# A change to a kernel

A Trainium2 kernel in raw Bass. Each change is traced through the code before it is run; then its result is given, and at the end why.

## The inputs

From the reference program:

~~~python
kernel_name = 'mk_metaformer_d1_conv_nhwc256_r4_55d271'
~~~

The reference program's inputs, by name, type and shape:

~~~text
x: float32 [1, 16, 128, 64]
L0_conv_ln_g: float32 [64]
L0_conv_ln_b: float32 [64]
L0_conv_Wq: float32 [64, 128]
L0_conv_Wkv: float32 [64, 256]
L0_conv_Wg: float32 [64, 128]
L0_conv_bg: float32 [128]
L0_conv_Wo: float32 [128, 64]
L0_conv_bo: float32 [64]
L0_ffn_Wr: float32 [64, 8]
L0_ffn_br: float32 [8]
L0_ffn_W1: float32 [8, 64, 128]
L0_ffn_b1: float32 [8, 128]
L0_ffn_W2: float32 [8, 128, 64]
L0_ffn_b2: float32 [8, 64]
L0_ffn_gamma: float32 [64]
L0_ffn_beta: float32 [64]
~~~

## The kernel

This version passes the check below. Parts that the changes do not touch are left out, as marked.

~~~python
from contextlib import ExitStack
import concourse.bass as bass
from concourse import mybir
F32 = mybir.dt.float32
F16 = mybir.dt.float16
U32 = mybir.dt.uint32
ALU = mybir.AluOpType
ACT = mybir.ActivationFunctionType
AX = mybir.AxisListType.X
ROWS, TOK, DIM = 16, 128, 64
HEADS, HD = 8, 16
INNER = HEADS * HD
EXPERTS, HID = 8, 128
TOKENS = ROWS * TOK
CHUNK = 4
CHUNKS = ROWS // CHUNK
EPS_OUTER, EPS_LN = 1e-6, 1e-5
CAPACITY = float(-(-TOKENS * 5 // (4 * EXPERTS)))
WSCALE = 64.0
SLOT, STACK = HD, 4 * HD
SHIFT = 3 * HD
QK = HEADS * STACK
STACKS = 2 * QK
VCOLS = 32
V_BUFS = 6
STEPS = ROWS + 9
S1_LATE, Q_LATE, U_LATE, GATED_LATE, OUT_LATE = 2, 3, 4, 5, 6
GROUPS = ((0, 2), (2, 4), (4, 8), (8, 12), (12, 16))
GROUP_LOAD = (0, 0, 1, 2, 2)
LOADS = ((0, 4), (4, 8), (8, 16))
CHUNK_LOAD = (0, 1, 2, 2)
MOMENTS_AT, CENTER_AT, SCALE_AT = (0, 0, 0, 1, 2), (0, 0, 0, 2, 3), (0, 0, 1, 3, 4)
SPLIT_AT, TRANSPOSE_AT = (0, 0, 2, 4, 6), (0, 1, 3, 5, 7)
V_BG, V_BO, V_GAMMA, V_BETA, V_ALL = 0, 128, 192, 256, 320
W_COLS = 4 * INNER
WARM_START, WARM_NORM, WARM_ROUTING = 4, 1, 5
def group_of(s):
    return next(g for g, (first, end) in enumerate(GROUPS) if first <= s < end)
def metaformer_kernel(nc, x, w, vectors, columns, w1, w2, b2, out):
    x_d = x.rearrange("p (s d) -> p s d", d=DIM)
    out_d = out.rearrange("p (s d) -> p s d", d=DIM)
    ctx = ExitStack()
    with ctx:
        def sb(name, shape, dt=F32):
            return ctx.enter_context(nc.sbuf_tensor(name, shape, dt))
        def sem(name):
            return ctx.enter_context(nc.semaphore(name))
# ... lines 48 to 65 left out
        ident = sb("ident", [128, 128])
        ident16 = sb("ident16", [128, 128], F16)
        ones = sb("ones", [128, 128])
        table_warm = sb("table_warm", [TOK, 1])
        neg_half = sb("neg_half", [TOK, ROWS])
        w_hi = sb("w_hi", [2 * DIM, 4 * INNER], F16)
        w_lo = sb("w_lo", [2 * DIM, 4 * INNER], F16)
        stats = sb("stats", [TOK, ROWS, 6])
# ... lines 74 to 83 left out
        q2_t = sb("q2_t", [128, 2, 4, TOK], F16)
# ... lines 85 to 92 left out
        og_t = sb("og_t", [INNER, 2, TOK])
# ... lines 94 to 96 left out
        tn = sb("tn", [TOK, ROWS, DIM])
        tn_split = sb("tn_split", [TOK, ROWS, 2, DIM], F16)
        tn_t = sb("tn_t", [2 * DIM, ROWS, TOK], F16)
        tc = sb("tc", [TOK, ROWS, DIM])
        t_beta = sb("t_beta", [TOK, ROWS, DIM])
# ... lines 102 to 114 left out
        b2_sel = sb("b2_sel", [TOK, DIM])
        w1_sel = sb("w1_sel", [2 * DIM, 2, 2, HID], F16)
        w2_sel = sb("w2_sel", [HID, 2, DIM])
        b1_sel = sb("b1_sel", [HID, 2])
# ... lines 119 to 125 left out
        zn = sb("zn", [TOK, ROWS, DIM])
        zg = sb("zg", [TOK, ROWS, DIM])
        res = sb("res", [TOK, ROWS, DIM])
        B_PROJ, B_TURN, B_S1, B_S2, B_U, B_UT = 0, 1, 2, 4, 6, 7
        single = {b: ctx.enter_context(nc.psum_tensor(f"bank{b}", [128, 512], F32)) for b in (B_PROJ, B_TURN)}
        pairs = {b: ctx.enter_context(nc.psum_tensor(f"banks{b}", [128, 1024], F32)) for b in (B_S1, B_S2)}
        single.update({b: ctx.enter_context(nc.psum_tensor(f"bank{b}", [128, 512], F32)) for b in (B_U, B_UT)})
        bank = [single[i][:, :] if i in single else pairs[i // 2 * 2][:, i % 2 * 512:i % 2 * 512 + 512] for i in range(8)]
        proj_p = bank[B_PROJ][:, :]
        w_p = bank[B_S2][:, :]
        ogt_p = bank[B_TURN][:, 0:TOK]
        tq2_p = bank[B_UT][:, 256:512].bitcast(F16).rearrange("c (p t) -> c p t", p=4)
        s1_p = [bank[B_S1 + a][:, :].rearrange("q (p k) -> q p k", p=4) for a in range(2)]
        s2_p = [bank[B_S2 + a][:, :].rearrange("k (p q) -> k p q", p=4) for a in range(2)]
        s1_both_p = pairs[B_S1][:, :].rearrange("q (a p k) -> q a p k", a=2, p=4)
        s2_both_p = pairs[B_S2][:, :].rearrange("k (a p q) -> k a p q", a=2, p=4)
        u_p = bank[B_U][:, 0:2 * TOK].rearrange("c (a q) -> c a q", a=2)
        ut_p = bank[B_UT][:, 0:2 * TOK].rearrange("q (h c) -> q h c", h=HEADS)
        y_p = bank[B_U][:, 2 * TOK:2 * TOK + DIM]
        x_tp_p = bank[B_TURN][:, 128:384].bitcast(F16).rearrange("c (s t) -> c s t", s=CHUNK)
        tn_tp_p = [bank[B_S1 + c][:, 0:256].bitcast(F16).rearrange("c (s t) -> c s t", s=CHUNK)
                   for c in range(CHUNKS)]
        mean_p = bank[B_TURN][0:DIM, 0:1]
        logits_p = bank[B_PROJ][0:1, 0:EXPERTS]
        shares_p = bank[7][:, 0:2]
        z_p = [bank[c][:, 0:CHUNK * DIM].rearrange("t (s d) -> t s d", s=CHUNK) for c in range(CHUNKS)]
        ld = {n: sem(f"loaded_{n}") for n in ("x0", "x1", "x2", "w", "vectors", "columns", "w1", "w2", "b2")}
        pool_order = sem("pool_order")
        dve_order = sem("dve_order")
        consts = sem("consts")
        ident_ok = sem("ident_ok")
        buffers_ok = sem("buffers_ok")
        fold_ok, w_folded, w_hi_ok, w_lo_ok = sem("fold_ok"), sem("w_folded"), sem("w_hi_ok"), sem("w_lo_ok")
        w1_hi_ok, w1_lo_ok = sem("w1_hi_ok"), sem("w1_lo_ok")
        mv_ok, rstd_ok, centered_ok, xn_ok = sem("mv_ok"), sem("rstd_ok"), sem("centered_ok"), sem("xn_ok")
        x_hi_ok, x_split_ok, x_tp, x_t_ok = sem("x_hi_ok"), sem("x_split_ok"), sem("x_tp"), sem("x_t_ok")
        x_bo_ok = sem("x_bo_ok")
        stats2_ok, mv2_ok, rstd2_ok, tn_ok = sem("stats2_ok"), sem("mv2_ok"), sem("rstd2_ok"), sem("tn_ok")
        tc_ok = sem("tc_ok")
        tn_hi_ok, tn_split_ok, tn_tp, tn_t_ok = sem("tn_hi_ok"), sem("tn_split_ok"), sem("tn_tp"), sem("tn_t_ok")
        proj_done, qkg_ok, proj_copied = sem("proj_done"), sem("qkg_ok"), sem("proj_copied")
        split_ok, gate_ok, tanh_done = sem("split_ok"), sem("gate_ok"), sem("tanh_done")
        stack_turned = [sem("stack_turned_even"), sem("stack_turned_odd")]
        s1_done, max_done = sem("s1_done"), sem("max_done")
        tq2_done, tq2_copied = sem("tq2_done"), sem("tq2_copied")
        s2_done, exp_done = sem("s2_done"), sem("exp_done")
        pv_done, u_copied, ut_done, ut_read = sem("pv_done"), sem("u_copied"), sem("ut_done"), sem("ut_read")
        og_ok, ogt_done, ogt_copied = sem("og_ok"), sem("ogt_done"), sem("ogt_copied")
        wo_done, t_ok = sem("wo_done"), sem("t_ok")
        mean_done, mean_ok, logits_done = sem("mean_done"), sem("mean_ok"), sem("logits_done")
        r_max, r_exp, top_i_ok = sem("r_max"), sem("r_exp"), sem("top_i_ok")
# ... lines 177 to 186 left out
        WIDE = [TOK, CHUNK, DIM]
        def live(s):
            return 0 <= s < ROWS
        def stack_slots(b, q_slot, k_slot):
            return bass.AP(stack, b * STACKS + q_slot * SLOT,
                           [[4 * STACKS, TOK], [QK + (k_slot - q_slot) * SLOT, 2], [STACK, HEADS], [1, HD]])
        def stack_twice(b):
            return bass.AP(stack, b * STACKS, [[4 * STACKS, TOK], [QK + SLOT, 2], [STACK, HEADS], [SLOT, 2], [1, HD]])
        def pair(b, which, p):
            first = which * QK + 2 * STACK * p
            return stack[:, b, first:first + 2 * STACK]
        @block.sync
        def _(sp):
            def load_x(n):
                r = slice(*LOADS[n])
                sp.dma_start(x_all[:, r, :], x_d[:, r, :]).then_inc(ld[f"x{n}"], 16)
            load_x(0)
            sp.wait_ge(ld["x0"], 16)
            load_x(1)
            load_x(2)
            sp.dma_start(columns_in[:, :], columns).then_inc(ld["columns"], 16)
            sp.dma_start(w1_in[:, :, :], w1.rearrange("d (e f) -> d e f", e=EXPERTS)).then_inc(ld["w1"], 16)
            sp.dma_start(w2_in[:, :, :], w2.rearrange("f (e d) -> f e d", e=EXPERTS)).then_inc(ld["w2"], 16)
            sp.dma_start(b2_b[:, :, :], b2.unsqueeze(0).broadcast_to([TOK, EXPERTS, DIM])).then_inc(ld["b2"], 16)
            def turn_stacks(s):
                sp.wait_ge(split_ok, s + 1)
                if s >= 2:
                    sp.wait_ge(stack_turned[s % 2], 16 * (s // 2))
                if s >= 4:
                    sp.wait_ge(s2_done, s - 3)
                sp.dma_start(qk_t[:, s % 4].rearrange("c a p t -> c (a p) t"), stack[:, s % 4, :],
                             transpose=True).then_inc(stack_turned[s % 2], 16)
            sp.wait_ge(buffers_ok, 1)
            for s in range(ROWS):
                turn_stacks(s)
            for c in range(CHUNKS - 1):
                r = slice(c * CHUNK, (c + 1) * CHUNK)
                sp.wait_ge(res_ok[c], 1)
                sp.dma_start(out_d[:, r, :], res[:, r, :]).then_inc(stored, 16)
            sp.wait_ge(stored, 16 * CHUNKS)
        @block.scalar
        def _(act):
            act.dma_start(w_in[:, :], w).then_inc(ld["w"], 16)
            act.wait_ge(consts, 2)
            nc.scalar.activation(table_warm[:, :], neg_half[:, 0:1], ACT.Exp)
            act.dma_start(vectors_b[:, :], vectors.broadcast_to([TOK, V_ALL])).then_inc(ld["vectors"], 16)
            def high_x(c):
                r = slice(*GROUPS[c])
                act.wait_ge(xn_ok, c + 1)
                nc.scalar.activation(x_split[:, r, 0, :], xn[:, r, :], ACT.Identity, bias=ones[:, 0:1]).then_inc(x_hi_ok, 1)
            def copy_x_t(c):
                act.wait_ge(x_tp, c + 1)
                first, end = GROUPS[c]
                nc.scalar.activation(x_t[:, first:end, :], x_tp_p[:, 0:end - first, :], ACT.Copy).then_inc(x_t_ok, 1)
            def projections(s):
                b = s % 4
                act.wait_ge(proj_done, s + 1)
                if s >= 4:
                    act.wait_ge(split_ok, s - 3)
                    act.wait_ge(gate_ok, s - 3)
                    act.wait_ge(tq2_done, s - 3)
                qk = proj_p[:, 0:2 * INNER].rearrange("t (a h c) -> t a h c", a=2, h=HEADS)
                nc.scalar.activation(stack_twice(b), qk.unsqueeze(3).broadcast_to([TOK, 2, HEADS, 2, HD]), ACT.Copy,
                                     scale=1 / WSCALE)
                nc.scalar.activation(qkg[:, b, :], proj_p[:, 0:3 * INNER], ACT.Copy,
                                     scale=1 / WSCALE).then_inc(qkg_ok, 1)
                if s >= V_BUFS:
                    act.wait_ge(pv_done, s - V_BUFS + 1)
                nc.scalar.activation(v_aug[:, s % V_BUFS, :, 0:HD],
                                     proj_p[:, 3 * INNER:4 * INNER].rearrange("t (h c) -> t h c", h=HEADS),
                                     ACT.Copy, scale=1 / WSCALE).then_inc(proj_copied, 1)
            def gates(s):
                b = s % 4
                act.wait_ge(gate_ok, s + 2)
                if s >= 4:
                    act.wait_ge(ut_read, s - 2)
                nc.scalar.activation(th[:, b:b + 2, :], gate[:, b:b + 2, :], ACT.Tanh, scale=0.5).then_inc(tanh_done, 1)
            def probabilities(s):
                act.wait_ge(s2_done, s + 1)
                if s >= 2:
                    act.wait_ge(pv_done, s - 1)
                nc.scalar.activation(prob[:, s % 2], s2_both_p, ACT.Exp, scale=HD ** -0.5).then_inc(exp_done, 1)
            def outputs(s):
                b = s % 2
                act.wait_ge(pv_done, s + 1)
                if s >= 2:
                    act.wait_ge(ut_done, s - 1)
                nc.scalar.activation(u_sb[:, b], u_p, ACT.Copy).then_inc(u_copied, 1)
            def gated(s):
                b = s % 2
                act.wait_ge(ogt_done, s + 1)
                if s >= 2:
                    act.wait_ge(wo_done, s - 1)
                nc.scalar.activation(og_t[:, b, :], ogt_p, ACT.Copy).then_inc(ogt_copied, 1)
            def high_t(c):
                r = slice(c * CHUNK, (c + 1) * CHUNK)
                act.wait_ge(tn_ok, c + 1)
                nc.scalar.activation(tn_split[:, r, 0, :], tn[:, r, :], ACT.Copy).then_inc(tn_hi_ok, 1)
            def copy_tn_t(c):
                act.wait_ge(tn_tp, c + 1)
                nc.scalar.activation(tn_t[:, c * CHUNK:(c + 1) * CHUNK, :], tn_tp_p[c], ACT.Copy).then_inc(tn_t_ok, 1)
            high_x(0)
            act.wait_ge(w_folded, 1)
            nc.scalar.activation(w_hi[:, :], w_p, ACT.Copy, scale=WSCALE).then_inc(w_hi_ok, 1)
            copy_x_t(0)
            for t in range(STEPS):
                for c in range(1, len(GROUPS)):
                    if t == SPLIT_AT[c]:
                        high_x(c)
                for c in range(1, len(GROUPS)):
                    if t == TRANSPOSE_AT[c]:
                        copy_x_t(c)
                if t == 15:
                    high_t(0)
                if t == 19:
                    high_t(1)
                if live(t):
                    projections(t)
                if live(t - U_LATE):
                    outputs(t - U_LATE)
                if live(t - GATED_LATE):
                    gated(t - GATED_LATE)
                if live(t - 2) and t % 2 == 0:
                    gates(t - 2)
                if live(t - Q_LATE):
                    probabilities(t - Q_LATE)
            copy_tn_t(0)
            copy_tn_t(1)
            high_t(2)
            def exponentials(n, src, width):
                act.wait_ge(r_max, n + 1)
                nc.scalar.activation(soft[0:1, n, 0:width], src, ACT.Exp, bias=soft_max[0:1, n:n + 1],
                                     accum_out=soft_sum[0:1, n:n + 1]).then_inc(r_exp, 1)
            high_t(3)
# ... lines 321 to 325 left out
            nc.scalar.activation(table_warm[:, :], neg_half[:, 0:1], ACT.Gelu)
            act.wait_ge(b1_sel_ok, 2)
            for c in range(CHUNKS):
                for j in range(2):
                    n = 2 * c + j
                    act.wait_ge(fc1_done, n + 1)
                    nc.scalar.activation(hid[:, j, c * 512:(c + 1) * 512], bank[n][:, :], ACT.Gelu,
                                         bias=b1_sel[:, j:j + 1], scale=1 / WSCALE).then_inc(gelu_done, 1)
            for c in range(CHUNKS - 1):
                if c < 2:
                    act.wait_ge(zg_pool_ok, c + 1)
                else:
                    act.wait_ge(zg_ok, 1)
                act.wait_ge(rstd3_ok, c + 1)
                for s in range(c * CHUNK, (c + 1) * CHUNK):
                    last = nc.scalar.activation(zn[:, s, :], zg[:, s, :], ACT.Copy, scale=rstd3[:, s:s + 1])
                last.then_inc(zn_ok, 1)
            r = slice((CHUNKS - 1) * CHUNK, ROWS)
            act.wait_ge(res_ok[CHUNKS - 1], 1)
            act.dma_start(out_d[:, r, :], res[:, r, :]).then_inc(stored, 16)
        @block.vector
        def _(dve):
            order = [0]
            def then_next(instruction):
                order[0] += 1
                instruction.then_inc(dve_order, 1)
                dve.wait_ge(dve_order, order[0])
            nc.vector.memset(ones[:, :], 1.0).then_inc(consts, 1)
            nc.vector.memset(neg_half[:, :], -0.5).then_inc(consts, 1)
            def wide(c):
                first, end = GROUPS[c]
                return slice(first, end), [TOK, end - first, DIM]
            def moments(c):
                rows = range(*GROUPS[c])
                dve.wait_ge(ld[f"x{GROUP_LOAD[c]}"], 16)
                for s in rows:
                    last = nc.vector.bn_stats(stats[:, s, :], x_all[:, s, :])
                then_next(last)
                for s in rows:
                    last = nc.vector.bn_aggr(mv[:, s, :], stats[:, s, :])
                last.then_inc(mv_ok, 1)
            def center_x(c):
                r, shape = wide(c)
                dve.wait_ge(mv_ok, c + 1)
                nc.vector.tensor_tensor(xn[:, r, :], x_all[:, r, :], mv[:, r, 0:1].broadcast_to(shape),
                                        ALU.subtract).then_inc(centered_ok, 1)
            def scale_x(c):
                r, shape = wide(c)
                dve.wait_ge(centered_ok, c + 1)
                dve.wait_ge(rstd_ok, c + 1)
                nc.vector.tensor_tensor(xn[:, r, :], xn[:, r, :], rstd[:, r].unsqueeze(2).broadcast_to(shape),
                                        ALU.mult).then_inc(xn_ok, 1)
            def low_x(c):
                r, _ = wide(c)
                dve.wait_ge(xn_ok, c + 1)
                dve.wait_ge(x_hi_ok, c + 1)
                nc.vector.scalar_tensor_tensor(out=x_split[:, r, 1, :], in0=xn[:, r, :], scalar=1.0, in1=x_split[:, r, 0, :],
                                               op0=ALU.add, op1=ALU.subtract).then_inc(x_split_ok, 1)
            def fold_norm():
                dve.wait_ge(ld["w"], 16)
                then_next(nc.vector.tensor_scalar(gain[:, :], ln_b, ln_g, 1.0 / DIM, ALU.subtract, ALU.mult))
                dve.wait_ge(ident_ok, 1)
                nc.vector.tensor_scalar(fold[:, :, :], ident[0:DIM, 0:DIM].unsqueeze(1).broadcast_to([DIM, 2, DIM]),
                                        ln_g, gain[:, 0:1], ALU.mult, ALU.add).then_inc(fold_ok, 1)
            def maxima(s):
                b = s % 4
                dve.wait_ge(s1_done, s + 1)
                q = stack[:, b, 0:QK].rearrange("t (p a c) -> t a p c", p=4, a=2)
                nc.vector.tensor_reduce(q[:, :, :, SHIFT], s1_both_p, AX, ALU.max, negate=True).then_inc(max_done, 1)
            def copy_q(s):
                b = s % 2
                dve.wait_ge(tq2_done, s + 1)
                if s >= 2:
                    dve.wait_ge(s2_done, s - 1)
                nc.vector.tensor_copy(q2_t[:, b], tq2_p).then_inc(tq2_copied, 1)
            def gate_outputs(s):
                b = s % 4
                dve.wait_ge(ut_done, s + 1)
                dve.wait_ge(tanh_done, s // 2 + 1)
                if s >= 4:
                    dve.wait_ge(og_ok, s - 3)
                nc.vector.reciprocal(rden[:, b, :], ut_p[:, :, HD])
                nc.vector.scalar_tensor_tensor(out=og1[:, b, :].rearrange("t (h c) -> t h c", h=HEADS),
                                               in0=th[:, b, :].rearrange("t (h c) -> t h c", h=HEADS), scalar=1.0,
                                               in1=ut_p[:, :, 0:HD], op0=ALU.add, op1=ALU.mult).then_inc(ut_read, 1)
            def residual(s):
                dve.wait_ge(wo_done, s + 1)
                dve.wait_ge(x_bo_ok, s // CHUNK + 1)
                nc.vector.tensor_tensor(t_all[:, s, :], y_p, x_bo[:, s, :], ALU.add).then_inc(t_ok, 1)
            def row_stats(s):
                dve.wait_ge(t_ok, s + 1)
                nc.vector.bn_stats(stats2[:, s, :], t_all[:, s, :]).then_inc(stats2_ok, 1)
            def row_moments(s):
                dve.wait_ge(stats2_ok, s + 1)
                nc.vector.bn_aggr(mv2[:, s, :], stats2[:, s, :]).then_inc(mv2_ok, 1)
            def norm_t(c):
                r = slice(c * CHUNK, (c + 1) * CHUNK)
                dve.wait_ge(mv2_ok, (c + 1) * CHUNK)
                nc.vector.tensor_tensor(tc[:, r, :], t_all[:, r, :], mv2[:, r, 0:1].broadcast_to(WIDE),
                                        ALU.subtract).then_inc(tc_ok, 1)
                dve.wait_ge(tc_ok, c + 1)
                dve.wait_ge(rstd2_ok, c + 1)
                nc.vector.tensor_tensor(tn[:, r, :], tc[:, r, :], rstd2[:, r].unsqueeze(2).broadcast_to(WIDE),
                                        ALU.mult).then_inc(tn_ok, 1)
            moments(0)
            center_x(0)
            fold_norm()
            scale_x(0)
            moments(1)
            low_x(0)
            center_x(1)
            dve.wait_ge(w_hi_ok, 1)
            nc.vector.scalar_tensor_tensor(out=w_lo[:, :], in0=w_p, scalar=WSCALE, in1=w_hi[:, :],
                                           op0=ALU.mult, op1=ALU.subtract).then_inc(w_lo_ok, 1)
            scale_x(1)
            for t in range(STEPS):
                for c in range(1, len(GROUPS)):
                    if t == SPLIT_AT[c]:
                        low_x(c)
                for c in range(2, len(GROUPS)):
                    if t == SCALE_AT[c]:
                        scale_x(c)
                for c in range(2, len(GROUPS)):
                    if t == MOMENTS_AT[c]:
                        moments(c)
                for c in range(2, len(GROUPS)):
                    if t == CENTER_AT[c]:
                        center_x(c)
                if t == 1:
                    dve.wait_ge(buffers_ok, 1)
                if live(t - S1_LATE):
                    maxima(t - S1_LATE)
                if live(t - U_LATE):
                    gate_outputs(t - U_LATE)
                if live(t - OUT_LATE):
                    residual(t - OUT_LATE)
                if live(t - S1_LATE):
                    copy_q(t - S1_LATE)
                if live(t - OUT_LATE - 1):
                    row_stats(t - OUT_LATE - 1)
                if live(t - OUT_LATE - 2):
                    row_moments(t - OUT_LATE - 2)
            norm_t(2)
            norm_t(3)
            dve.wait_ge(mean_done, 1)
            nc.vector.tensor_scalar(mean_col[:, :], mean_p, 1.0 / TOKENS, None, ALU.mult).then_inc(mean_ok, 1)
            dve.wait_ge(logits_done, 1)
            nc.vector.tensor_reduce(soft_max[0:1, 0:1], logits_p, AX, ALU.max, negate=True).then_inc(r_max, 1)
            dve.wait_ge(r_exp, 1)
            then_next(nc.vector.reciprocal(soft_inv[0:1, 0:1], soft_sum[0:1, 0:1]))
            then_next(nc.vector.tensor_scalar(capped[0:1, :], soft[0:1, 0, :], soft_inv[0:1, 0:1], CAPACITY / TOKENS,
                                              ALU.mult, ALU.min))
            nc.vector.tensor_reduce(soft_max[0:1, 1:2], capped[0:1, :], AX, ALU.max, negate=True).then_inc(r_max, 1)
            dve.wait_ge(r_exp, 2)
            then_next(nc.vector.reciprocal(soft_inv[0:1, 1:2], soft_sum[0:1, 1:2]))
# ... lines 481 to 503 left out
            def add_z(c):
                r = slice(c * CHUNK, (c + 1) * CHUNK)
                dve.wait_ge(fc2_done, c + 1)
                dve.wait_ge(tn_b2_ok, c + 1)
                nc.vector.tensor_tensor(z[:, r, :], z_p[c], tn_b2[:, r, :], ALU.add).then_inc(z_ok, 1)
            def stats_z(c):
                dve.wait_ge(z_ok, c + 1)
                for s in range(c * CHUNK, (c + 1) * CHUNK):
                    last = nc.vector.bn_stats(stats3[:, s, :], z[:, s, :])
                last.then_inc(stats3_ok, 1)
            def moments_z(c):
                dve.wait_ge(stats3_ok, c + 1)
                for s in range(c * CHUNK, (c + 1) * CHUNK):
                    last = nc.vector.bn_aggr(mv3[:, s, :], stats3[:, s, :])
                last.then_inc(mv3_ok, 1)
            def center_z(c):
                r = slice(c * CHUNK, (c + 1) * CHUNK)
                dve.wait_ge(mv3_ok, c + 1)
                nc.vector.tensor_tensor(zc[:, r, :], z[:, r, :], mv3[:, r, 0:1].broadcast_to(WIDE), ALU.subtract).then_inc(zc_ok, 1)
            def weight_z(c):
                r = slice(c * CHUNK, (c + 1) * CHUNK)
                dve.wait_ge(zc_ok, c + 1)
                dve.wait_ge(ld["vectors"], 16)
                nc.vector.tensor_tensor(zg[:, r, :], zc[:, r, :], gamma_b.unsqueeze(1).broadcast_to(WIDE),
                                        ALU.mult).then_inc(zg_ok, 1)
# ... lines 529 to 549 left out
        def _(pool):
            order = [0]
            def then_next(instruction):
                order[0] += 1
                instruction.then_inc(pool_order, 1)
                pool.wait_ge(pool_order, order[0])
            def power(c, mv_, rstd_, scale, eps, rstd_sem):
                r = slice(*c)
                then_next(nc.gpsimd.tensor_scalar(rstd_[:, r], mv_[:, r, 1], scale, eps, ALU.mult, ALU.add))
                nc.gpsimd.tensor_tensor(rstd_[:, r], rstd_[:, r], neg_half[:, r], ALU.pow).then_inc(rstd_sem, 1)
            def power_x(c):
                pool.wait_ge(mv_ok, c + 1)
                power(GROUPS[c], mv, rstd, 1.0 + EPS_LN, EPS_LN * EPS_OUTER, rstd_ok)
            def add_bo(c):
                r = slice(c * CHUNK, (c + 1) * CHUNK)
                pool.wait_ge(ld[f"x{CHUNK_LOAD[c]}"], 16)
                pool.wait_ge(ld["vectors"], 16)
                nc.gpsimd.tensor_tensor(x_bo[:, r, :], x_all[:, r, :], bo_b.unsqueeze(1).broadcast_to(WIDE),
                                        ALU.add).then_inc(x_bo_ok, 1)
            def power_t(c):
                pool.wait_ge(mv2_ok, (c + 1) * CHUNK)
                power((c * CHUNK, (c + 1) * CHUNK), mv2, rstd2, 1.0, EPS_LN, rstd2_ok)
            def center_t(c):
                r = slice(c * CHUNK, (c + 1) * CHUNK)
                pool.wait_ge(mv2_ok, (c + 1) * CHUNK)
                nc.gpsimd.tensor_tensor(tc[:, r, :], t_all[:, r, :], mv2[:, r, 0:1].broadcast_to(WIDE),
                                        ALU.subtract).then_inc(tc_ok, 1)
            def scale_t(c):
                r = slice(c * CHUNK, (c + 1) * CHUNK)
                pool.wait_ge(tc_ok, c + 1)
                pool.wait_ge(rstd2_ok, c + 1)
                nc.gpsimd.tensor_tensor(tn[:, r, :], tc[:, r, :], rstd2[:, r].unsqueeze(2).broadcast_to(WIDE),
                                        ALU.mult).then_inc(tn_ok, 1)
            def low_t(c):
                r = slice(c * CHUNK, (c + 1) * CHUNK)
                pool.wait_ge(tn_ok, c + 1)
                pool.wait_ge(tn_hi_ok, c + 1)
                nc.gpsimd.tensor_tensor(tn_split[:, r, 1, :], tn[:, r, :], tn_split[:, r, 0, :], ALU.subtract).then_inc(tn_split_ok, 1)
            def add_beta(c):
                r = slice(c * CHUNK, (c + 1) * CHUNK)
                pool.wait_ge(ld["vectors"], 16)
                pool.wait_ge(t_ok, (c + 1) * CHUNK)
                nc.gpsimd.tensor_tensor(t_beta[:, r, :], t_all[:, r, :], beta_b.unsqueeze(1).broadcast_to(WIDE),
                                        ALU.add).then_inc(t_beta_ok, 1)
            def gate_input(s):
                b = s % 4
                pool.wait_ge(qkg_ok, s + 1)
                if s >= 4:
                    pool.wait_ge(tanh_done, (s - 4) // 2 + 1)
                nc.gpsimd.tensor_tensor(gate[:, b, :], qkg[:, b, 2 * INNER:3 * INNER], bg_b, ALU.add).then_inc(gate_ok, 1)
            def low(s):
                b = s % 4
                pool.wait_ge(qkg_ok, s + 1)
                nc.gpsimd.tensor_tensor(stack_slots(b, 2, 0),
                                        qkg[:, b, 0:2 * INNER].rearrange("t (a h c) -> t a h c", a=2, h=HEADS),
                                        stack_slots(b, 0, 1), ALU.subtract).then_inc(split_ok, 1)
            def divide(s):
                b = s % 4
                pool.wait_ge(ut_read, s + 1)
                if s >= 4:
                    pool.wait_ge(ogt_done, s - 3)
                nc.gpsimd.tensor_tensor(og[:, b, :].rearrange("t (h c) -> t h c", h=HEADS),
                                        og1[:, b, :].rearrange("t (h c) -> t h c", h=HEADS),
                                        rden[:, b, :].unsqueeze(2).broadcast_to([TOK, HEADS, HD]),
                                        ALU.mult).then_inc(og_ok, 1)
            pool.wait_ge(consts, 2)
            nc.gpsimd.affine_select(out=ident[:, :], in_=ones[:, :], compare_op=ALU.is_equal, fill=0.0, base=0,
                                    pattern=[[-1, 128]], channel_multiplier=1).then_inc(ident_ok, 1)
            pool.wait_ge(ident_ok, 1)
            nc.gpsimd.tensor_copy(ident16[:, :], ident[:, :]).then_inc(ident_ok, 1)
            for first in (0, QK):
                v = stack[:, :, first:first + QK].rearrange("t b (h c) -> t b h c", c=STACK)
# ... lines 622 to 625 left out
            then_next(nc.gpsimd.memset(v_aug[:, :, :, HD], 2.0))
            pool.sem_inc(buffers_ok, 1)
            power_x(0)
            power_x(1)
            for t in range(STEPS):
                if t in (3, 6, 8, 10):
                    add_bo((3, 6, 8, 10).index(t))
                for c in range(2):
# ... lines 634 to 637 left out
                    if t == 14 + 4 * c:
                        scale_t(c)
                    if t == 15 + 4 * c:
                        low_t(c)
                if live(t):
                    low(t)
                    if t == 0:
                        pool.wait_ge(ld["vectors"], 16)
                    gate_input(t)
                for c in range(2, len(GROUPS)):
                    if t == MOMENTS_AT[c]:
                        power_x(c)
                if live(t - U_LATE):
                    divide(t - U_LATE)
            power_t(2)
            power_t(3)
            low_t(2)
            low_t(3)
            for c in range(CHUNKS):
                add_beta(c)
            pool.wait_ge(top_i_ok, 1)
            expert = [pool.value_load(top_i[0:1, j:j + 1], min_val=0, max_val=EXPERTS - 1) for j in range(2)]
            pool.wait_ge(ld["columns"], 16)
            for j in range(2):
                nc.gpsimd.tensor_copy(b1_sel[:, j:j + 1], b1_t[:, bass.ds(expert[j], 1)]).then_inc(b1_sel_ok, 1)
            pool.wait_ge(ld["b2"], 16)
# ... lines 664 to 675 left out
            for c in range(CHUNKS):
                pool.wait_ge(mv3_ok, c + 1)
                power((c * CHUNK, (c + 1) * CHUNK), mv3, rstd3, 1.0, EPS_LN, rstd3_ok)
                if c < 2:
                    r = slice(c * CHUNK, (c + 1) * CHUNK)
                    pool.wait_ge(zc_ok, c + 1)
                    pool.wait_ge(ld["vectors"], 16)
                    nc.gpsimd.tensor_tensor(zg[:, r, :], zc[:, r, :], gamma_b.unsqueeze(1).broadcast_to(WIDE),
                                            ALU.mult).then_inc(zg_pool_ok, 1)
                if 0 < c < CHUNKS - 1:
                    r = slice((c - 1) * CHUNK, c * CHUNK)
                    pool.wait_ge(zn_ok, c)
                    nc.gpsimd.tensor_tensor(res[:, r, :], zn[:, r, :], t_beta[:, r, :], ALU.add).then_inc(res_ok[c - 1], 1)
        @block.tensor
        def _(pe):
            def transpose_x(c):
                pe.wait_ge(x_split_ok, c + 1)
                if c > 0:
                    pe.wait_ge(x_t_ok, c)
                if TRANSPOSE_AT[c] > GATED_LATE:
                    pe.wait_ge(ogt_copied, TRANSPOSE_AT[c] - GATED_LATE)
                first, end = GROUPS[c]
                for i in range(end - first):
                    last = nc.tensor.transpose(x_tp_p[:, i, :], x_split[:, first + i].rearrange("t l d -> t (l d)"),
                                               ident16[:, :])
                last.then_inc(x_tp, 1)
            def project(s):
                pe.wait_ge(x_t_ok, group_of(s) + 1)
                if s > 0:
                    pe.wait_ge(proj_copied, s)
                if s == 0:
                    pe.wait_ge(w_hi_ok, 1)
                nc.tensor.matmul(proj_p, x_t[:, s, :], w_hi[:, :], start=True, stop=False)
                if s == 0:
                    pe.wait_ge(w_lo_ok, 1)
                nc.tensor.matmul(proj_p, x_t[:, s, :], w_lo[:, :], start=False, stop=True).then_inc(proj_done, 1)
            def scores(s):
                b = s % 4
                pe.wait_ge(stack_turned[s % 2], 16 * (s // 2 + 1))
                if s > 0:
                    pe.wait_ge(max_done, s)
                for p in range(4):
                    for a in range(2):
                        r = slice(64 * a, 64 * a + SHIFT)
                        last = nc.tensor.matmul(s1_p[a][:, p, :], qk_t[r, b, 0, p, :], qk_t[r, b, 1, p, :],
                                                start=True, stop=True)
                last.then_inc(s1_done, 1)
            def transpose_q(s):
                b = s % 4
                pe.wait_ge(max_done, s + 1)
                if s > 0:
                    pe.wait_ge(tq2_copied, s)
                if s > 1:
                    pe.wait_ge(ut_read, s - 1)
                for p in range(4):
                    last = nc.tensor.transpose(tq2_p[:, p, :], pair(b, 0, p), ident16[:, :])
                last.then_inc(tq2_done, 1)
            def shifted_scores(s):
                b = s % 2
                pe.wait_ge(tq2_copied, s + 1)
                if s > 0:
                    pe.wait_ge(exp_done, s)
                for p in range(4):
                    for a in range(2):
                        r = slice(64 * a, 64 * a + STACK)
                        last = nc.tensor.matmul(s2_p[a][:, p, :], qk_t[r, s % 4, 1, p, :], q2_t[r, b, p, :],
                                                start=True, stop=True)
                last.then_inc(s2_done, 1)
            def values(s):
                b = s % V_BUFS
                pe.wait_ge(exp_done, s + 1)
                pe.wait_ge(proj_copied, s + 1)
                if s > 0:
                    pe.wait_ge(u_copied, s)
                if s > 2:
                    pe.wait_ge(t_ok, s - 2)
                for a in range(2):
                    for p in range(4):
                        last = nc.tensor.matmul(u_p[32 * p:32 * p + 32, a, :], v_aug[:, b, 2 * p + a, :],
                                                prob[:, s % 2, a, p, :], start=True, stop=True)
                last.then_inc(pv_done, 1)
            def transpose_outputs(s):
                pe.wait_ge(u_copied, s + 1)
                pe.wait_ge(tq2_copied, min(s + 2, ROWS))
                if s == ROWS - 1:
                    pe.wait_ge(ut_read, s)
                for a in range(2):
                    last = nc.tensor.transpose(ut_p.rearrange("q (p a) c -> q p a c", a=2)[:, :, a, :],
                                               u_sb[:, s % 2, a, :], ident[:, :])
                last.then_inc(ut_done, 1)
            def transpose_gated(s):
                pe.wait_ge(og_ok, s + 1)
                pe.wait_ge(x_t_ok, sum(at <= s + GATED_LATE for at in TRANSPOSE_AT))
                if s > 0:
                    pe.wait_ge(ogt_copied, s)
                nc.tensor.transpose(ogt_p, og[:, s % 4, :], ident[:, :]).then_inc(ogt_done, 1)
            def project_out(s):
                if s == 0:
                    pe.wait_ge(ld["columns"], 16)
                pe.wait_ge(ogt_copied, s + 1)
                pe.wait_ge(u_copied, min(s + 3, ROWS))
                if s > 0:
                    pe.wait_ge(t_ok, s)
                nc.tensor.matmul(y_p, og_t[:, s % 2, :], wo, start=True, stop=True).then_inc(wo_done, 1)
            def sum_tokens(c):
                pe.wait_ge(tc_ok, c + 1)
                pe.wait_ge(rstd2_ok, c + 1)
                for s in range(c * CHUNK, (c + 1) * CHUNK):
                    last = nc.tensor.matmul(mean_p, tc[:, s, :], rstd2[:, s:s + 1], start=s == 0, stop=s == ROWS - 1)
                if c == CHUNKS - 1:
                    last.then_inc(mean_done, 1)
            def transpose_tn(c):
                pe.wait_ge(tn_split_ok, c + 1)
                if c < 2:
                    pe.wait_ge(max_done, ROWS)
                else:
                    pe.wait_ge(exp_done, ROWS)
                for i in range(CHUNK):
                    last = nc.tensor.transpose(tn_tp_p[c][:, i, :],
                                               tn_split[:, c * CHUNK + i].rearrange("t l d -> t (l d)"), ident16[:, :])
                last.then_inc(tn_tp, 1)
            def stay_warm(target, columns, count):
                with pe.Fori(0, count):
                    for _ in range(4):
                        nc.tensor.matmul(target, ident16[:, :], columns, start=True, stop=True)
            def filler(count):
                for _ in range(count):
                    nc.tensor.matmul(bank[B_S2 + 1][:, 0:256], ident16[:, :], ones[:, :].bitcast(F16), start=True, stop=True)
            pe.wait_ge(ident_ok, 2)
            stay_warm(bank[B_S1][:, 0:256], ones[:, :].bitcast(F16), WARM_START)
            pe.wait_ge(fold_ok, 1)
            nc.tensor.matmul(w_p, fold[:, :, :].rearrange("d a c -> d (a c)"), w_in[:, 0:W_COLS], start=True,
                             stop=True).then_inc(w_folded, 1)
            transpose_x(0)
            def between_last_rows():
                pe.wait_ge(proj_copied, ROWS)
                stay_warm(bank[B_PROJ][:, 0:256], ones[:, :].bitcast(F16), 1)
            for t in range(STEPS):
                if t == 1:
                    pe.wait_ge(buffers_ok, 1)
                for c in range(1, len(GROUPS)):
                    if t == TRANSPOSE_AT[c]:
                        transpose_x(c)
                for _ in range({19: 1, 20: 2, 21: 1}.get(t, 0)):
                    between_last_rows()
                if t == 20:
                    transpose_tn(0)
                    transpose_tn(1)
                if t == 1:
                    filler(8)
                if live(t):
                    project(t)
                if t <= 2:
                    filler(6)
                if live(t - Q_LATE):
                    transpose_q(t - Q_LATE)
                if live(t - S1_LATE):
                    scores(t - S1_LATE)
                if live(t - U_LATE):
                    values(t - U_LATE)
                if live(t - GATED_LATE):
                    transpose_gated(t - GATED_LATE)
                if live(t - Q_LATE):
                    shifted_scores(t - Q_LATE)
                if live(t - U_LATE):
                    transpose_outputs(t - U_LATE)
                if live(t - OUT_LATE):
                    project_out(t - OUT_LATE)
            pe.wait_ge(ld["columns"], 16)
            nc.tensor.matmul(logits_p, ones[0:1, 0:1], br_row, start=True, stop=False)
            for c in range(CHUNKS):
                sum_tokens(c)
                if c == CHUNKS - 2:
                    pe.wait_ge(t_ok, ROWS)
                    stay_warm(bank[B_U][:, 0:256], ones[:, :].bitcast(F16), WARM_NORM)
            pe.wait_ge(mean_ok, 1)
            nc.tensor.matmul(logits_p, mean_col[:, :], wr, start=False, stop=True).then_inc(logits_done, 1)
            transpose_tn(2)
            transpose_tn(3)
            stay_warm(bank[B_U][:, 0:256], ones[:, :].bitcast(F16), WARM_ROUTING)
            def fc1(c):
                pe.wait_ge(tn_t_ok, c + 1)
                for j in range(2):
# ... lines 859 to 863 left out
                    for part in range(2):
                        if c == 0:
                            pe.wait_ge(w1_lo_ok if part else w1_hi_ok, j + 1)
                        last = nc.tensor.matmul(bank[n][:, :], w1_sel[:, j, part, :],
                                                tn_t[:, c * CHUNK:(c + 1) * CHUNK, :].rearrange("c s t -> c (s t)"),
                                                start=part == 0, stop=part == 1)
                    last.then_inc(fc1_done, 1)
            def fc2(c):
                pe.wait_ge(gelu_done, 2 * c + 2)
                pe.wait_ge(w2_sel_ok, 2)
                for i in range(CHUNK):
                    s = c * CHUNK + i
                    for j in range(2):
                        last = nc.tensor.matmul(z_p[c][:, i, :], hid[:, j, s * TOK:(s + 1) * TOK], w2_sel[:, j, :],
                                                start=j == 0, stop=j == 1)
                last.then_inc(fc2_done, 1)
            fc1(0)
            pe.wait_ge(shares_ok, 1)
            nc.tensor.matmul(shares_p, ones[0:1, :], shares[0:1, :], start=True, stop=True).then_inc(shares_done, 1)
            fc1(1)
            for c in range(CHUNKS):
# ... lines 885 to 887 left out
def kernel(**inputs):
# ... lines 889 to 899 left out
    laid_out = {
# ... lines 901 to 906 left out
        "w1": _np.tile(a["L0_ffn_W1"].transpose(1, 0, 2).reshape(DIM, EXPERTS * HID), (2, 1)),
# ... lines 908 to 912 left out
    for name, value in laid_out.items():
        value = _np.ascontiguousarray(value)
        arrays[f"in_{name}"] = value
        args.append(nc.dram_tensor(f"in_{name}", value.shape, _mybir.dt.from_np(value.dtype), kind="ExternalInput").ap())
    args.append(nc.dram_tensor("out_0", (TOK, ROWS * DIM), _mybir.dt.float32, kind="ExternalOutput").ap())
# ... lines 918 to 921 left out
~~~

## The check

Each version is built for the chip and then run in the instruction-level simulator with its race detector on. The run must end, and the outputs must be finite and agree with the reference within bounds. A version can fail by a data race, a semaphore race, a deadlock, NaN or inf, wrong values, a read of memory that it has not written, or a refusal by the build. The simulator fills memory that was never written with NaN and refuses most reads of bytes that still belong to an earlier tile.

## Change 1, to the kernel above

~~~diff
--- before.py
+++ after.py
@@ -24,7 +24,9 @@
 VCOLS = 32
 V_BUFS = 6
 STEPS = ROWS + 9
+Q_FREE = 13
 S1_LATE, Q_LATE, U_LATE, GATED_LATE, OUT_LATE = 2, 3, 4, 5, 6
+UT_LATE = 4
 GROUPS = ((0, 2), (2, 4), (4, 8), (8, 12), (12, 16))
 GROUP_LOAD = (0, 0, 1, 2, 2)
 LOADS = ((0, 4), (4, 8), (8, 16))
@@ -135,6 +137,7 @@
         w_p = bank[B_S2][:, :]
         ogt_p = bank[B_TURN][:, 0:TOK]
         tq2_p = bank[B_UT][:, 256:512].bitcast(F16).rearrange("c (p t) -> c p t", p=4)
+        tq2_free_p = bank[B_PROJ][:, 0:256].bitcast(F16).rearrange("c (p t) -> c p t", p=4)
         s1_p = [bank[B_S1 + a][:, :].rearrange("q (p k) -> q p k", p=4) for a in range(2)]
         s2_p = [bank[B_S2 + a][:, :].rearrange("k (p q) -> k p q", p=4) for a in range(2)]
         s1_both_p = pairs[B_S1][:, :].rearrange("q (a p k) -> q a p k", a=2, p=4)
@@ -272,12 +275,6 @@
                 if s >= 2:
                     act.wait_ge(ut_done, s - 1)
                 nc.scalar.activation(u_sb[:, b], u_p, ACT.Copy).then_inc(u_copied, 1)
-            def gated(s):
-                b = s % 2
-                act.wait_ge(ogt_done, s + 1)
-                if s >= 2:
-                    act.wait_ge(wo_done, s - 1)
-                nc.scalar.activation(og_t[:, b, :], ogt_p, ACT.Copy).then_inc(ogt_copied, 1)
             def high_t(c):
                 r = slice(c * CHUNK, (c + 1) * CHUNK)
                 act.wait_ge(tn_ok, c + 1)
@@ -304,8 +301,6 @@
                     projections(t)
                 if live(t - U_LATE):
                     outputs(t - U_LATE)
-                if live(t - GATED_LATE):
-                    gated(t - GATED_LATE)
                 if live(t - 2) and t % 2 == 0:
                     gates(t - 2)
                 if live(t - Q_LATE):
@@ -397,7 +392,13 @@
                 dve.wait_ge(tq2_done, s + 1)
                 if s >= 2:
                     dve.wait_ge(s2_done, s - 1)
-                nc.vector.tensor_copy(q2_t[:, b], tq2_p).then_inc(tq2_copied, 1)
+                nc.vector.tensor_copy(q2_t[:, b], tq2_free_p if s >= Q_FREE else tq2_p).then_inc(tq2_copied, 1)
+            def gated(s):
+                b = s % 2
+                dve.wait_ge(ogt_done, s + 1)
+                if s >= 2:
+                    dve.wait_ge(wo_done, s - 1)
+                nc.vector.tensor_copy(og_t[:, b, :], ogt_p).then_inc(ogt_copied, 1)
             def gate_outputs(s):
                 b = s % 4
                 dve.wait_ge(ut_done, s + 1)
@@ -439,6 +440,8 @@
                                            op0=ALU.mult, op1=ALU.subtract).then_inc(w_lo_ok, 1)
             scale_x(1)
             for t in range(STEPS):
+                if t == 1:
+                    dve.wait_ge(buffers_ok, 1)
                 for c in range(1, len(GROUPS)):
                     if t == SPLIT_AT[c]:
                         low_x(c)
@@ -451,12 +454,12 @@
                 for c in range(2, len(GROUPS)):
                     if t == CENTER_AT[c]:
                         center_x(c)
-                if t == 1:
-                    dve.wait_ge(buffers_ok, 1)
                 if live(t - S1_LATE):
                     maxima(t - S1_LATE)
-                if live(t - U_LATE):
-                    gate_outputs(t - U_LATE)
+                if live(t - GATED_LATE):
+                    gated(t - GATED_LATE)
+                if live(t - UT_LATE):
+                    gate_outputs(t - UT_LATE)
                 if live(t - OUT_LATE):
                     residual(t - OUT_LATE)
                 if live(t - S1_LATE):
@@ -647,8 +650,8 @@
                 for c in range(2, len(GROUPS)):
                     if t == MOMENTS_AT[c]:
                         power_x(c)
-                if live(t - U_LATE):
-                    divide(t - U_LATE)
+                if live(t - UT_LATE):
+                    divide(t - UT_LATE)
             power_t(2)
             power_t(3)
             low_t(2)
@@ -688,12 +691,15 @@
                     nc.gpsimd.tensor_tensor(res[:, r, :], zn[:, r, :], t_beta[:, r, :], ALU.add).then_inc(res_ok[c - 1], 1)
         @block.tensor
         def _(pe):
+            issued = {"x": 0, "u": 0, "y": 0, "turned": 0, "gated": 0, "q": 0}
+            def drained(name, signal):
+                if issued[name] > 0:
+                    pe.wait_ge(signal, issued[name])
             def transpose_x(c):
                 pe.wait_ge(x_split_ok, c + 1)
-                if c > 0:
-                    pe.wait_ge(x_t_ok, c)
-                if TRANSPOSE_AT[c] > GATED_LATE:
-                    pe.wait_ge(ogt_copied, TRANSPOSE_AT[c] - GATED_LATE)
+                drained("x", x_t_ok)
+                drained("gated", ogt_copied)
+                issued["x"] += 1
                 first, end = GROUPS[c]
                 for i in range(end - first):
                     last = nc.tensor.transpose(x_tp_p[:, i, :], x_split[:, first + i].rearrange("t l d -> t (l d)"),
@@ -723,12 +729,14 @@
             def transpose_q(s):
                 b = s % 4
                 pe.wait_ge(max_done, s + 1)
-                if s > 0:
-                    pe.wait_ge(tq2_copied, s)
-                if s > 1:
-                    pe.wait_ge(ut_read, s - 1)
+                drained("q", tq2_copied)
+                if s < Q_FREE:
+                    drained("turned", ut_read)
+                elif s == Q_FREE:
+                    pe.wait_ge(proj_copied, ROWS)
+                issued["q"] += 1
                 for p in range(4):
-                    last = nc.tensor.transpose(tq2_p[:, p, :], pair(b, 0, p), ident16[:, :])
+                    last = nc.tensor.transpose((tq2_free_p if s >= Q_FREE else tq2_p)[:, p, :], pair(b, 0, p), ident16[:, :])
                 last.then_inc(tq2_done, 1)
             def shifted_scores(s):
                 b = s % 2
@@ -745,10 +753,9 @@
                 b = s % V_BUFS
                 pe.wait_ge(exp_done, s + 1)
                 pe.wait_ge(proj_copied, s + 1)
-                if s > 0:
-                    pe.wait_ge(u_copied, s)
-                if s > 2:
-                    pe.wait_ge(t_ok, s - 2)
+                drained("u", u_copied)
+                drained("y", t_ok)
+                issued["u"] += 1
                 for a in range(2):
                     for p in range(4):
                         last = nc.tensor.matmul(u_p[32 * p:32 * p + 32, a, :], v_aug[:, b, 2 * p + a, :],
@@ -756,26 +763,26 @@
                 last.then_inc(pv_done, 1)
             def transpose_outputs(s):
                 pe.wait_ge(u_copied, s + 1)
-                pe.wait_ge(tq2_copied, min(s + 2, ROWS))
-                if s == ROWS - 1:
-                    pe.wait_ge(ut_read, s)
+                drained("turned", ut_read)
+                drained("q", tq2_copied)
+                issued["turned"] += 1
                 for a in range(2):
                     last = nc.tensor.transpose(ut_p.rearrange("q (p a) c -> q p a c", a=2)[:, :, a, :],
                                                u_sb[:, s % 2, a, :], ident[:, :])
                 last.then_inc(ut_done, 1)
             def transpose_gated(s):
                 pe.wait_ge(og_ok, s + 1)
-                pe.wait_ge(x_t_ok, sum(at <= s + GATED_LATE for at in TRANSPOSE_AT))
-                if s > 0:
-                    pe.wait_ge(ogt_copied, s)
+                drained("gated", ogt_copied)
+                drained("x", x_t_ok)
+                issued["gated"] += 1
                 nc.tensor.transpose(ogt_p, og[:, s % 4, :], ident[:, :]).then_inc(ogt_done, 1)
             def project_out(s):
                 if s == 0:
                     pe.wait_ge(ld["columns"], 16)
                 pe.wait_ge(ogt_copied, s + 1)
-                pe.wait_ge(u_copied, min(s + 3, ROWS))
-                if s > 0:
-                    pe.wait_ge(t_ok, s)
+                drained("u", u_copied)
+                drained("y", t_ok)
+                issued["y"] += 1
                 nc.tensor.matmul(y_p, og_t[:, s % 2, :], wo, start=True, stop=True).then_inc(wo_done, 1)
             def sum_tokens(c):
                 pe.wait_ge(tc_ok, c + 1)
@@ -798,9 +805,9 @@
                 with pe.Fori(0, count):
                     for _ in range(4):
                         nc.tensor.matmul(target, ident16[:, :], columns, start=True, stop=True)
-            def filler(count):
+            def filler(count, target=B_S2):
                 for _ in range(count):
-                    nc.tensor.matmul(bank[B_S2 + 1][:, 0:256], ident16[:, :], ones[:, :].bitcast(F16), start=True, stop=True)
+                    nc.tensor.matmul(bank[target][:, 0:256], ident16[:, :], ones[:, :].bitcast(F16), start=True, stop=True)
             pe.wait_ge(ident_ok, 2)
             stay_warm(bank[B_S1][:, 0:256], ones[:, :].bitcast(F16), WARM_START)
             pe.wait_ge(fold_ok, 1)
@@ -808,8 +815,8 @@
                              stop=True).then_inc(w_folded, 1)
             transpose_x(0)
             def between_last_rows():
-                pe.wait_ge(proj_copied, ROWS)
-                stay_warm(bank[B_PROJ][:, 0:256], ones[:, :].bitcast(F16), 1)
+                pe.wait_ge(max_done, ROWS)
+                stay_warm(bank[B_S1][:, 0:256], ones[:, :].bitcast(F16), 1)
             for t in range(STEPS):
                 if t == 1:
                     pe.wait_ge(buffers_ok, 1)
@@ -820,6 +827,7 @@
                     between_last_rows()
                 if t == 20:
                     transpose_tn(0)
+                if t == 20:
                     transpose_tn(1)
                 if t == 1:
                     filler(8)
@@ -827,6 +835,9 @@
                     project(t)
                 if t <= 2:
                     filler(6)
+                elif t <= 6:
+                    pe.wait_ge(max_done, t - S1_LATE)
+                    filler(4, B_S1)
                 if live(t - Q_LATE):
                     transpose_q(t - Q_LATE)
                 if live(t - S1_LATE):
@@ -837,8 +848,8 @@
                     transpose_gated(t - GATED_LATE)
                 if live(t - Q_LATE):
                     shifted_scores(t - Q_LATE)
-                if live(t - U_LATE):
-                    transpose_outputs(t - U_LATE)
+                if live(t - UT_LATE):
+                    transpose_outputs(t - UT_LATE)
                 if live(t - OUT_LATE):
                     project_out(t - OUT_LATE)
             pe.wait_ge(ld["columns"], 16)
~~~

### Trace

1. The diff, in order.
- New constants `Q_FREE = 13` and `UT_LATE = 4` (equal to `U_LATE`).
- `tq2_free_p`: fp16 view of bank 0, fp32 columns 0:256.
- `gated` moves from ACT to DVE: reads `ogt_p` (bank 1), writes `og_t`, waits `ogt_done`/`wo_done`, increments `ogt_copied`.
- `copy_q` reads bank 0 for s >= 13, otherwise bank 7.
- DVE's `buffers_ok` wait moves to the top of t = 1.
- `gate_outputs`, `divide` and `transpose_outputs` use `UT_LATE`.
- PE: `issued`/`drained` replace hand-counted waits in `transpose_x`, `transpose_q`, `values`, `transpose_outputs`, `transpose_gated`, `project_out`.
- `transpose_q` writes bank 0 for s >= 13, after `proj_copied` 16 at s = 13.
- `filler` defaults to bank 4 (was 5); new `filler(4, B_S1)` on bank 2 for t = 3..6.
- `between_last_rows` waits `max_done` 16 and writes bank 2 columns 0:256 (was `proj_copied`, bank 0).
- `transpose_tn(0)` and `(1)` sit under two identical tests, t == 20.

2. Does `drained` give the old counts? PE order at t is transpose_x, project(t), filler, transpose_q(t-3), scores(t-2), values(t-4), transpose_gated(t-5), shifted_scores(t-3), transpose_outputs(t-4), project_out(t-6).
- `values(t-4)`: "u" is t-4, matching the old s; "y" holds projections through row t-7, so t-6, matching the old s-2.
- `transpose_q(t-3)`: "q" is t-3, matching s; "turned" counts outputs through row t-5, so t-4, matching s-1.
- `transpose_outputs(t-4)`: "q" is t-2, the old s+2, capped at 16. "turned" is t-4, that is, s: asked only at s = 15 before, now at every row from 1 on. It needs `gate_outputs(t-5)` at DVE t-1, whose input came from PE t-1.
- `project_out(t-6)`: "u" is t-3, the old s+3; "y" is t-6, the old s.
- `transpose_x(4)` at t = 7: "gated" is 2, the old 7-5. `transpose_gated` drains every x transpose issued, the old sum.
No protection is lost here.

3. Can moving `gated` to DVE deadlock? DVE at t runs maxima(t-2), gated(t-5), gate_outputs(t-4), residual(t-6), copy_q(t-2).
- First trip t = 5: `gated(0)` needs `ogt_done` 1 from PE t = 5, which needs `og_ok` 1 from `divide(0)` at Pool t = 4, fed by `gate_outputs(0)` at DVE t = 4.
- Middle t = 10: `gated(5)` needs `ogt_done` 6 (PE 10) and `wo_done` 4 (`project_out(3)`, PE 9). `transpose_gated(5)` needs `ogt_copied` 5, from DVE 9.
- `copy_q(8)` at DVE 10 needs `transpose_q(8)` at PE 11; that needs maxima(8) and `ut_read` 7 (`gate_outputs(6)`), both earlier in DVE 10. `project_out(4)`, ahead of it in PE 10, needs `ogt_copied` 5 from DVE 9.
- Last t = 20: `gated(15)` needs `ogt_done` 16 (PE 20) and `wo_done` 14 (PE 19).
Every edge goes to earlier work, so no cycle. The copy itself is one fp32 PSUM input to SBUF, which VectorE may do; the Trainium skill's PSUM page allows VectorE reads there. `og_t` slot reuse is held by `wo_done` s-1.

4. Is the moved `buffers_ok` wait reachable? Pool increments it before `power_x(0)`; the printed setup needs `consts` and its own operations, all issued earlier by DVE. The early wait cannot hold up its own producer, on the printed lines.

5. Is bank 0 free for queries from row 13? `transpose_q(13)` runs at PE t = 16, after `project(15)` at t = 15, and waits `proj_copied` 16, raised by the last of ACT's three reads in FIFO order. ACT's `projections(15)` needs `tq2_done` 12, from PE t = 14. `copy_q(13)` waits `tq2_done` 14. `transpose_q(14)` drains `tq2_copied` 14. Afterwards `logits_p` rewrites bank 0; `shifted_scores(15)` at t = 18 had already waited `tq2_copied` 16 on the same queue. Row 12's bank 7 copy is drained before `transpose_outputs(12)`. This relocation holds.

6. Does `filler` on bank 4 overwrite `w_p` before ACT and DVE read it? At t = 0 filler follows `project(0)`, which waits `w_hi_ok` and `w_lo_ok`. The next use of bank 4 is `shifted_scores(0)` at t = 3 on PE. Closed.

7. `filler(4, B_S1)` at t = 3 waits `max_done` 1, the only reader of scores(0) in bank 2; scores(1) follows on PE with start=True. At t = 6 it waits `max_done` 4 (maxima(3), DVE t = 5), after scores(3) at PE t = 5. No stale reader and no cycle.

8. Is bank 2 free whenever `between_last_rows` writes it? The loop is `{19: 1, 20: 2, 21: 1}`.
- t = 19: `max_done` 16 was raised by maxima(15), DVE t = 17, so the scores are dead. One batch of four matmuls lands in bank 2, columns 0:256.
- t = 20: two batches, then `transpose_tn(0)` writes `tn_tp_p[0]`, which is `bank[B_S1 + 0][:, 0:256]`, the same bytes of bank 2, and increments `tn_tp` to 1.
- t = 21: one more batch. Its only wait is `max_done` 16, already met. It overwrites bank 2 columns 0:256, every partition, with ident16 times the bit-cast ones.

9. Does anything make that t = 21 batch wait for the reader of `tn_tp_p[0]`? The reader is ACT's `copy_tn_t(0)`, after the ACT loop: `act.wait_ge(tn_tp, c + 1)`, then a Copy from `tn_tp_p[c]`, incrementing `tn_t_ok`. PE first waits `tn_t_ok` in `fc1`, after the loop. Between the t = 20 transposes and the t = 21 batch PE runs `transpose_gated(15)` and `project_out(14)`, waiting on `og_ok`, `ogt_copied`, `x_t_ok`, `u_copied` and `t_ok`; none follows `copy_tn_t(0)`. `u_copied` 16 comes from `outputs(15)` at ACT t = 19, before the copy. With `gated` gone from ACT, nothing remains in its loop after t = 19, so the copy can start as soon as `tn_tp` is 1, beside PE.

10. So the read of bank 2 by ACT and the write by PE are unordered. The old target, bank 0, held nothing live at t = 21. The Trainium skill's PSUM page says a TensorE write against a ScalarE read of one bank and quadrant must be semaphore-guarded and that the hardware does not arbitrate. If the write wins, chunk 0's transposed tokens are lost and fc1 gets filler data; that value fault depends on timing.

11. Forecast: waits, moved `gated` and bank 0 reuse hold, but the t = 21 warm batch and `copy_tn_t(0)` meet in bank 2 without ordering on every schedule. The race is certain and the wrong values are only possible, so a data race should be reported first.

Verdict before the run: it fails with a data race (chance of passing: 3 in 100).

### Result

The version failed with a data race.

~~~text
PsumBankConflict: PSUM bank conflict (core 0): PE WRITE(banks2) and the earlier Activation READ(banks2) both use PSUM bank 2, partitions 0-31, and nothing orders them: the earlier instruction is Activation instruction #105 and engine PE is only synchronized with Activation instructions through #104.
Prior Instruction I-383 : ACT Activation wait:S[tn_tp]>=1 out=[dt.float16@tn_t_set:[[2048, 128], [1, 512]]] in=[dt.float16@banks2_set:[[2048, 128], [1, 512]], 0, 1, 0] func=ActivationFunctionType.Copy  update:S[tn_t_ok]++1
Current Instruction I-2335 :  PE Matmult out=[dt.float32@banks2_set:[[1024, 128], [1, 256]]] in=[dt.float16@ones_set:[[256, 128], [1, 256]], dt.float16@ident16_set:[[128, 128], [1, 128]]] start_tensor_calc=True stop_tensor_calc=True tile_size=(128, 128) tile_position=(0, 0) 
~~~

## Trying a fix

Steps 8 to 10 found it: the reader is `copy_tn_t(0)`, Activation #105 (I-383); I-2335 is the t = 21 `stay_warm` matmul, and PE knows Activation only through #104. The warm target must leave bank 2; bank 0 is drained once `tq2_copied` is 16.

~~~diff
--- before.py
+++ after.py
@@ -816,6 +816,6 @@
             transpose_x(0)
             def between_last_rows():
-                pe.wait_ge(max_done, ROWS)
-                stay_warm(bank[B_S1][:, 0:256], ones[:, :].bitcast(F16), 1)
+                pe.wait_ge(tq2_copied, ROWS)
+                stay_warm(bank[B_PROJ][:, 0:256], ones[:, :].bitcast(F16), 1)
             for t in range(STEPS):
                 if t == 1:
~~~

Bank 0's last reader before the batches is `copy_q(15)`, counted by `tq2_copied` 16, which `shifted_scores(15)` already awaited at t = 18; so the new wait adds no cycle. ACT's projection reads ended before `transpose_q(13)`. The first later bank 0 writer is the `logits_p` matmul, on PE with `start=True`. Banks 1, 6 and 7 stay guarded by the drains. The remaining risk is a fault past t = 21 that this stop hid, perhaps at a left-out line. Chance of passing: 90 in 100.

The patched version passed the check.

The pass confirms that the warm batches no longer meet `copy_tn_t(0)`, and the race is cured, since no batch writes bank 2 after the transposes. The patched version was not run on a chip. It gives up the change's bank 2 warm target in `between_last_rows`; the rest of the change stays. The new wait adds no order, because PE had already waited for that count.

## Why change 1 failed

The deciding rule, from the message and the Trainium skill's PSUM page: a TensorE write and a ScalarE read of one bank and quadrant need a semaphore between them. The passing kernel at the top sent these batches to `bank[B_PROJ]`, which held nothing live after `proj_copied` 16, so they never met the transposed tokens. A chip is exposed too: the page says hardware does not arbitrate, so the copy may return wrong data or filler; not run.

The trace in hindsight. The forecast was right. Step 9 decided it, by finding that no wait between the t = 20 transposes and the t = 21 batch follows `copy_tn_t(0)`. Step 8 supplied the shared bytes and the 1, 2, 1 trip counts. In step 4 the words "all issued earlier by DVE" fit the `consts` memsets alone, since Pool issues its own operations; that step also rests in part on left-out Pool setup lines and says so with "on the printed lines". The patched version keeps the moved `gated`, the bank 0 queries and the `drained` waits and passes, which bears out steps 2, 3 and 5 for the simulator. The wrong values named in step 10 were never observed, and the patched version no longer has that overwrite.

To carry over. When warm-up or filler matmuls are moved to another PSUM bank, check every trip of the helper against what that bank holds at that trip, including results written between two trips whose reader is on another engine. A wait that was met before the first trip protects none of the later data.
